# A change to a kernel

A Trainium2 kernel in raw Bass. Each change is traced through the code before it is run; then its result is given, and at the end why.

## The inputs

From the reference program:

~~~python
kernel_name = 'mk_decoder_postln_d2_seqx_r4_54d250'
~~~

The reference program's inputs, by name, type and shape:

~~~text
x: float32 [4, 1024, 256]
ctx_768: float32 [4, 77, 192]
L0_attn_w_attn: float32 [256, 768]
L0_attn_b_attn: float32 [768]
L0_attn_la_attn: float32 [256, 16]
L0_attn_lb_attn: float32 [16, 768]
L0_attn_w_proj: float32 [256, 256]
L0_attn_b_proj: float32 [256]
L0_attn_la_proj: float32 [256, 16]
L0_attn_lb_proj: float32 [16, 256]
L0_attn_kv_scale: float32 []
L0_attn_kv_zero_point: float32 []
L0_xattn_Wq: float32 [256, 256]
L0_xattn_bq: float32 [256]
L0_xattn_Wk: float32 [192, 256]
L0_xattn_bk: float32 [256]
L0_xattn_Wv: float32 [192, 256]
L0_xattn_bv: float32 [256]
L0_xattn_Wo: float32 [256, 256]
L0_xattn_bo: float32 [256]
L0_ffn_w1: float32 [1024, 256]
L0_ffn_conv_w: float32 [1024, 1, 3]
L0_ffn_conv_b: float32 [1024]
L0_ffn_w2: float32 [256, 1024]
L1_attn_A: float32 [64]
L1_attn_B_w: float32 [64, 256]
L1_attn_B_b: float32 [64]
L1_attn_C_w: float32 [256, 64]
L1_attn_C_b: float32 [256]
L1_attn_D_w: float32 [256, 256]
L1_attn_D_b: float32 [256]
L1_xattn_Wq: float32 [256, 1024]
L1_xattn_Wk: float32 [192, 1024]
L1_xattn_Wv: float32 [192, 1024]
L1_xattn_Wo: float32 [1024, 256]
L1_xattn_bo: float32 [256]
L1_ffn_ln1_g: float32 [256]
L1_ffn_ln1_b: float32 [256]
L1_ffn_w1: float32 [1024, 256]
L1_ffn_b1: float32 [1024]
L1_ffn_ln2_g: float32 [1024]
L1_ffn_ln2_b: float32 [1024]
L1_ffn_w2: float32 [256, 1024]
L1_ffn_b2: float32 [256]
~~~

## The kernel

This version passes the check below. Parts that the changes do not touch are left out, as marked.

~~~python
from contextlib import ExitStack
import numpy as np
import concourse.bass as bass
from concourse import mybir
from concourse.alu_op_type import AluOpType as ALU
F32 = mybir.dt.float32
BF16 = mybir.dt.bfloat16
ACT = mybir.ActivationFunctionType
AX = mybir.AxisListType
B, S, D = 4, 1024, 256
P = 128
NT = B * S // P
NC = S // P
KD = D // P
H0, DH0 = 16, 16
NCTX, DC = 77, 192
HID = 1024
KH = HID // P
# ... lines 19 to 21 left out
SC = H0 * NCTX
VR, VN = 112, SC // 112
BANK = 512
# ... lines 25 to 27 left out
W = S + 2
# ... lines 29 to 31 left out
    def __init__(self, nc, name):
        self.nc, self.name, self.held = nc, name, []
    def sems(self, names):
        got = [self.nc.alloc_semaphore(f"{self.name}_{n}") for n in names.split()]
        self.held += got
        return got
    def slots(self, name, n):
        return self.sems(" ".join(f"{name}{u}" for u in range(n)))
    def end(self):
        self.nc.all_engine_barrier()
        self.nc.clear_and_free_semaphores(self.held)
        self.nc.all_engine_barrier()
def decoder(nc, A, out):
    V, G, C, T, SP = nc.vector, nc.gpsimd, nc.scalar, nc.tensor, nc.sync
    top = ExitStack()
    def sb(ctx, name, shape, dt=F32):
        return ctx.enter_context(nc.sbuf_tensor(name, shape, dt))
    def ring(ctx, name, n, shape, dt=F32):
        return [sb(ctx, f"{name}{u}", shape, dt) for u in range(n)]
    PS = top.enter_context(nc.psum_tensor("PS", [P, 8 * BANK], F32))
    def bank(i, n=1):
        return PS[:, i * BANK:(i + n) * BANK]
    X = sb(top, "X", [P, NT, D])
    ident = sb(top, "ident", [P, P])
# ... lines 56 to 61 left out
        at = (i % B) * S + (i // B) * P
        return slice(at, at + P)
    def row(name):
        return A[name].partition_broadcast(P)
# ... lines 66 to 71 left out
        def __init__(self, st, ctx, name, width, n=4):
            self.n, self.k, self.w = n, -(-width // BANK), min(BANK, width)
            self.six = ring(ctx, f"{name}_six", n, [P, 2, 6])
            self.mv, self.ve = ring(ctx, f"{name}_mv", n, [P, 2]), ring(ctx, f"{name}_ve", n, [P, 1])
            self.rs = ring(ctx, f"{name}_rs", n, [P, 1])
            self.stats_done, self.aggr_done, self.ve_done, self.rstd_done = st.sems(
                f"{name}_stats {name}_aggr {name}_ve {name}_rstd")
# ... lines 79 to 97 left out
        def __init__(self, st, ctx, name, n=4):
            self.n = n
            self.amax, self.qs = ring(ctx, f"{name}_amax", n, [P, 1]), ring(ctx, f"{name}_qs", n, [P, 1])
            self.max_done, self.level_done, self.inv_done, self.scaled_done = st.sems(
                f"{name}_max {name}_level {name}_inv {name}_scaled")
# ... lines 103 to 118 left out
    st = Stage(nc, "init")
# ... lines 120 to 123 left out
        G.affine_select(out=ident[:, :], in_=ident[:, :], compare_op=ALU.not_equal, fill=1.0,
                        base=0, pattern=[[-1, P]], channel_multiplier=1).then_inc(i_ident, 1)
# ... lines 126 to 133 left out
    mid = ExitStack()
# ... lines 135 to 145 left out
        ctx, st = ExitStack(), Stage(nc, "qkv")
        w = sb(ctx, "wqkv", [P, KD, 3 * D])
        bqk, bv = sb(ctx, "bqk", [P, 4]), sb(ctx, "bv", [P, D])
# ... lines 149 to 156 left out
        tr, xT_done, qk_mm, v_mm, q32_done, hi_done, r1_done, mid_done, lo_done = st.sems("tr xT qk_mm v_mm q32 hi r1 mid lo")
# ... lines 158 to 308 left out
    def self_attention():
        ctx, st = ExitStack(), Stage(nc, "attn")
        R, QUADS, PAIRS, BEHIND = 7, NT // 2, NT, 14
# ... lines 312 to 323 left out
        ROWS = [(0, 0, 1, 0), (1, 0, 2, 1), (2, 0, 3, 2), (3, 0, 4, 3), (4, 0, 4, 4), (4, 4, 1, 8),
# ... lines 325 to 327 left out
        NR, NK = len(ROWS), len(KEYS)
# ... lines 329 to 529 left out
        def pool():
            G.memset(maskw[:, :], 0.0).then_inc(m_zero, 1)
            G.wait_ge(m_zero, 1)
            G.affine_select(out=maskw[:, BANK - P:], in_=maskw[:, BANK - P:], compare_op=ALU.is_ge, fill=NEG,
                            base=0, pattern=[[-1, P]], channel_multiplier=1).then_inc(m_made, 1)
            G.memset(maskf[:, :], 0.0).then_inc(m_zero, 1)
            G.wait_ge(m_zero, 2)
            G.affine_select(out=maskf[:, :], in_=maskf[:, :], compare_op=ALU.is_ge, fill=NEG,
                            base=0, pattern=[[1, P]], channel_multiplier=-1).then_inc(m_made, 1)
            G.wait_ge(m_made, 2)
            G.tensor_scalar(maskk[:, :], maskf[:, :], 1.0, 0.0, ALU.mult, ALU.add).then_inc(m_made, 1)
            def negated(i):
# ... lines 542 to 555 left out
                G.tensor_scalar(out_[:, :, 2, :], n_[:, :, :], 1.0, 0.0, ALU.mult, ALU.add).then_inc(neg, 1)
# ... lines 557 to 560 left out
        sp()
        pe()
        act()
        dve()
        pool()
# ... lines 566 to 574 stand in the diff
            self.part, self.sum, self.inv = (sb(ctx, f"{self.name}_{x}", [P, 1]) for x in ("part", "sum", "inv"))
            n = self.name
            self.w_in, self.summed, self.scaled, self.inv_done, self.low, self.high, self.wb_done, self.turned, self.copied = st.sems(
                f"{n}_in {n}_summed {n}_scaled {n}_inv {n}_low {n}_high {n}_wb {n}_turned {n}_copied")
        def half(self, store, u):
            flat = store[:, :].rearrange("p (h n) -> p h n", h=2)
            return flat[:, u, :]
        def sp(self):
            if self.behind:
                SP.wait_ge(self.behind.wb_done, 2)
            SP.dma_start(self.raw[:, :].rearrange("p (k n) -> p k n", n=self.cols),
                         self.dram.rearrange("(k p) n -> p k n", p=P)).then_inc(self.w_in, 16)
# ... lines 587 to 627 left out
        def act(self, s):
            k = s - self.first
            if k == 1:
                C.wait_ge(self.turned, 1)
                C.copy(self.sum[:, :], bank(3)[:, 0:1]).then_inc(self.copied, 1)
            if 10 <= k < 14:
                C.wait_ge(self.turned, k - 8)
                C.copy(self.wT[:, :, :].rearrange("p a b -> p (a b)")[:, (k - 10) * BANK:(k - 9) * BANK],
                       bank(3)[:, 0:D].bitcast(BF16)).then_inc(self.copied, 1)
    class Recurrence:
        def __init__(self, ctx):
            self.BU = self.ST = sb(ctx, "ST", [P, 2, S])
            self.aexp, self.bb = sb(ctx, "aexp", [P, 1]), sb(ctx, "bb", [P, 1])
            self.BwT, self.CwT = sb(ctx, "BwT", [P, KD, STATE]), sb(ctx, "CwT", [P, D])
            self.DwT, self.cd = sb(ctx, "DwT", [P, KD, D]), sb(ctx, "cd", [P, D])
            self.zero = sb(ctx, "zero", [P, 1])
            self.st, self.t = Stage(nc, "rec"), 0
            self.fed, self.step = self.st.sems("fed step")
# ... lines 646 to 655 left out
        def host(self, st, ctx, first):
            self.first = first
            self.bw, self.cwt = sb(ctx, "bw", [STATE, D]), sb(ctx, "cwt", [P, KD, 2, STATE])
            self.dw, self.db = sb(ctx, "dw", [P, KD, D]), sb(ctx, "db", [P, D])
            self.w_in, self.turned, self.copied = st.sems("rec_in rec_turned rec_copied")
# ... lines 661 to 670 left out
        def dve(self, s):
            if s == self.first:
                V.memset(self.zero[:, :], 0.0)
                V.wait_ge(self.w_in, 160)
                V.tensor_add(self.cd[:, :], self.cd[:, :], self.db[:, :])
# ... lines 676 to 687 left out
        def pe_free(self, s):
            if 0 <= s - self.first < 4:
                T.wait_ge(self.copied, s - self.first + 1)
        def act(self, s):
            k, of = s - self.first, bank(3)[:, 0:D]
            if 0 <= k < 4:
                C.wait_ge(self.turned, k + 1)
                if k == 0:
                    C.activation(self.aexp[:, :], self.aexp[:, :], ACT.Exp)
                    C.copy(self.BwT[:, :, :], of[:, 0:P].rearrange("p (k n) -> p k n", k=KD)).then_inc(self.copied, 1)
                elif k == 1:
# ... lines 699 to 933 stand in the diff
        PLACE = {0: 0, 1: 1, 6: 2, 2: 3, 3: 4, 7: 5, 4: 6, 5: 7}
        def __init__(self):
            self.ctx = ph = ExitStack()
            self.L, self.nblk, self.wdt = "L0_xattn_", KD, 2 * NCTX
# ... lines 938 to 943 left out
            self.bo, self.bcol = sb(ph, L + "bo", [P, D]), sb(ph, L + "bcol", [P, 3, KD])
            self.KX, self.VB = sb(ph, L + "KX", [P, KD, B, 4 * NCTX]), sb(ph, L + "VB", [VR, nm, B, 32])
            self.wq, self.wo = sb(ph, L + "wq", [P, KD, D]), sb(ph, L + "wo", [P, KD, D])
        def prepare(self):
            L, wdt, bcol, KX, VB, meets = self.L, self.wdt, self.bcol, self.KX, self.VB, self.meets
            st, pre = Stage(nc, L + "pre"), ExitStack()
            ctx_s, ctxT = sb(pre, L + "ctx", [NCTX, B, DC]), sb(pre, L + "ctxT", [P, 2, B * NCTX])
            wk, wv = sb(pre, L + "wk", [P, 2, D]), sb(pre, L + "wv", [P, 2, D])
            kT, vT = sb(pre, L + "kT", [P, KD, B * NCTX]), sb(pre, L + "vT", [P, KD, B * NCTX])
            hm, two, four = sb(pre, L + "hm", [P, 8]), sb(pre, L + "two", [P, 2]), sb(pre, L + "four", [P, 4])
            VX = ring(pre, L + "VX", 2, [P, KD, VR + wdt + VR])
            cw, TURNED = ((0, P), (1, DC - P)), ((0, 1, 6, 7), (2, 3, 4, 5))
            ctx_in, k_in, v_in, w_in, hm_step, of_done, turned, ctxT_done = st.sems("ctx_in k_in v_in w_in hm of turned ctxT")
            k_proj, k_done, v_proj, v_done, zeroed, vx_done, v_tr, v_copy = st.sems("k_proj k_done v_proj v_done zeroed vx v_tr v_copy")
            def sp():
# ... lines 959 to 970 left out
            def pool():
                G.memset(hm[:, :], 1.0).then_inc(hm_step, 1)
                G.wait_ge(hm_step, 1)
                G.affine_select(out=hm[:, :], in_=hm[:, :], compare_op=ALU.is_ge, fill=0.0, base=0,
                                pattern=[[-16, 8]], channel_multiplier=1).then_inc(hm_step, 1)
                G.wait_ge(hm_step, 2)
                G.affine_select(out=hm[:, :], in_=hm[:, :], compare_op=ALU.is_ge, fill=0.0,
                                base=15, pattern=[[16, 8]], channel_multiplier=-1).then_inc(hm_step, 1)
# ... lines 979 to 1037 left out
            def act():
                for k, n in cw:
                    C.wait_ge(turned, 1)
                    C.copy(ctxT[0:n, k, :], bank(k)[0:n, 0:B * NCTX]).then_inc(ctxT_done, 1)
                for b in range(B):
                    C.wait_ge(v_tr, 4 * (b + 1))
                    for g in range(4):
                        n0, n = self.of_g[g][0], len(self.of_g[g])
                        C.copy(VB[:, n0:n0 + n, b, :], bank(TURNED[b % 2][g])[0:VR, 0:32 * n].rearrange("p (n d) -> p n d", d=32)).then_inc(v_copy, 1)
# ... lines 1047 to 1053 left out
    def cross_layer0(XQ, RS, w1, w2, R):
        x = PairedCross()
        x.prepare()
        ctx, st = x.ctx, Stage(nc, "cross0")
        nblk, bo, bcol = x.nblk, x.bo, x.bcol
# ... lines 1059 to 1083 left out
        def sp():
            w1.sp()
            R.sp()
            for i in range(NT):
                if i == 16:
                    w2.sp()
                if i >= 3:
                    SP.wait_ge(c_xn, i - 2)
                SP.dma_start(cx[i % 3][:, :], x_rows[tokens(i), :]).then_inc(x_in[i % 3], 16)
# ... lines 1093 to 1231 left out
        def act():
            tb = bank(3)[:, D:2 * D].bitcast(BF16)
            for j in range(LAST + 1):
# ... lines 1235 to 1260 left out
                if on(f):
# ... lines 1262 to 1264 left out
                    for q in range(nblk):
                        last = C.activation(qT[f % 2][:, q * P:(q + 1) * P], bank(3)[:, q * P:(q + 1) * P], ACT.Identity,
                                            bias=bcol[:, 0, q:q + 1], scale=1.0)
# ... lines 1268 to 1271 left out
        def pool():
            for j in range(LAST + 1):
# ... lines 1274 to 1293 left out
                w2.pool(j)
        sp()
        pe()
        dve()
        act()
# ... lines 1299 to 1305 stand in the diff
        h, c0, g = ring(ctx, "f_h", 3, [P, KH, HW]), ring(ctx, "f_c0", 2, [P, KH, P]), ring(ctx, "f_g", 2, [P, KH, P])
        tmp, hq, hqT = ring(ctx, "f_tmp", 2, [P, HID]), ring(ctx, "f_hq", 2, [P, HID], BF16), ring(ctx, "f_hqT", 2, [P, HID], BF16)
        y, xT, ds = ring(ctx, "f_y", 2, [P, D]), ring(ctx, "f_xT", 2, [P, D]), ring(ctx, "f_ds", 4, [P, 1])
        conv_in, conv_ready, f_mm, f_h, f_cm, f_cC, f_cL, f_cR, f_silu = st.sems(
# ... lines 1310 to 1315 stand in the diff
        def sp():
# ... lines 1317 to 1322 stand in the diff
            for j in range(NT + 4):
                a, c, d = j, j - 3, j - 4
                if on(d):
# ... lines 1326 to 1328 left out
                    transposes(hq[d % 2], bank(6).bitcast(BF16), KH).then_inc(f_hqtr, 1)
                if on(c):
                    T.wait_ge(f_silu, c + 1)
                    if c >= 1:
                        T.wait_ge(qF.scaled_done, c)
                    transposes(g[c % 2][:, :, :].rearrange("p k n -> p (k n)"), bank(4, 2), KH).then_inc(f_gtr, 1)
# ... lines 1335 to 1343 stand in the diff
                        T.wait_ge(f_h, a)
                    for q in range(KH):
                        at = (q // 3) * BANK + (q % 3) * HW
                        for k in range(KD):
# ... lines 1348 to 1357 stand in the diff
                        last = T.matmul(bank(3)[rows(d), D:D + P], R.BwT[:, k, :], xT[d % 2][:, k * P:(k + 1) * P],
# ... lines 1359 to 1364 stand in the diff
            def tap(i, k, src, dst):
                for q in range(KH):
                    last = V.scalar_tensor_tensor(dst[i % 2][:, q, :], h[i % 3][:, q, k:k + P], cw[:, q, k:k + 1],
                                                  src[i % 2][:, q, :], ALU.mult, ALU.add)
                return last
            for j in range(NT + 4):
                a, b, c, d = j, j - 2, j - 3, j - 4
                if on(d):
# ... lines 1373 to 1375 left out
                    V.tensor_copy(hqT[d % 2][:, :], bank(6).bitcast(BF16)).then_inc(f_hqT, 1)
# ... lines 1377 to 1379 left out
                if on(b):
                    V.wait_ge(f_cC, b + 1)
                    if b >= 2:
                        V.wait_ge(f_gtr, b - 1)
# ... lines 1384 to 1390 stand in the diff
                    V.wait_ge(f_y, d + 1)
                    nF.dve_stats(d, y[d % 2])
                if on(c):
# ... lines 1394 to 1399 left out
                if on(d):
                    nF.dve_apply(d, X[:, d, :], y[d % 2][:, :]).then_inc(f_xn, 1)
# ... lines 1402 to 1419 left out
                if on(d):
                    V.wait_ge(f_bmm, d + 1)
                    V.tensor_scalar(R.BU[rows(d), (d % B) // 2, (d // B) * P:(d // B) * P + P], bank(3)[rows(d), D:D + P],
                                    R.bb[rows(d), :], None, ALU.add).then_inc(R.fed, 1)
                if on(c):
                    V.tensor_scalar(ds[c % 4][:, :], qF.amax[c % 4][:, :], w2.scale[:, :], None, ALU.mult).then_inc(f_ds, 1)
        def act():
            for j in range(NT + 4):
                b = j - 2
                if j >= 8:
                    R.act_states(9)
# ... lines 1431 to 1436 stand in the diff
            for j in range(NT + 4):
                m, d = j - 1, j - 4
                if on(m):
# ... lines 1440 to 1444 left out
                    G.tensor_tensor(c0[m % 2][:, :, :], h[m % 3][:, :, 1:P + 1], cw[:, :, 1:2].broadcast_to([P, KH, P]), ALU.mult).then_inc(f_cm, 1)
                    G.wait_ge(f_cm, m + 1)
# ... lines 1447 to 1452 stand in the diff
        act()
# ... lines 1454 to 1464 stand in the diff
        pT = ring(ctx, "l_pT", 2, [VR, VN * P])
        i_tr, i_xT, i_mm, i_xb, i_y, i_xn = st.sems("i_tr i_xT i_mm i_xb i_y i_xn")
        d_tr, d_xT, d_xb, d_sc, d_mx, d_sub, d_exp, d_den, d_rden, d_p, d_ptr, d_pT, d_mm, d_y, d_xn = st.sems(
# ... lines 1468 to 1479 left out
        def sp():
            w1.sp()
            w2.sp()
        def pe():
            for j in range(LAST + 1):
# ... lines 1485 to 1491 left out
                if on(sc):
# ... lines 1493 to 1495 left out
                    for c0 in range(0, SC, BANK):
                        end = min(c0 + BANK, SC)
# ... lines 1498 to 1537 left out
        def dve():
            for j in range(LAST + 1):
# ... lines 1540 to 1561 left out
                if on(o):
# ... lines 1563 to 1568 left out
                    nD.dve_apply(o, X[:, o, :], xb[o % 4][:, :]).then_inc(d_xn, 1)
                w1.dve(j)
                w2.dve(j)
        def act():
            for j in range(LAST + 1):
                c, sc, f, p = j - 1, j - 4, j - 3, j - 5
                R.act_states(3)
# ... lines 1576 to 1582 stand in the diff
                        C.wait_ge(d_sc, f - 1)
                    C.copy(xT[f % 2][:, :], bank(3)[:, 0:D]).then_inc(d_xT, 1)
                R.act_states(3)
# ... lines 1586 to 1596 left out
        def pool():
            for j in range(LAST + 1):
# ... lines 1599 to 1608 left out
                if on(f):
# ... lines 1610 to 1612 left out
                    G.tensor_tensor(xb[f % 4][:, :], X[:, f, :], bo[:, :], ALU.add).then_inc(d_xb, 1)
# ... lines 1614 to 1617 left out
        sp()
        pe()
        dve()
        act()
        pool()
# ... lines 1623 to 1629 stand in the diff
        bh, bo = sb(ctx, "j_bh", [P, HID]), sb(ctx, "j_bo", [P, D])
        up, down = sb(ctx, "j_up", [P, 1]), sb(ctx, "j_down", [P, 1])
# ... lines 1632 to 1638 stand in the diff
            "vec_in consts ln lg lb xb ds tr xqT mm h gelu")
        j_l2g, j_l2b, j_t2, j_ds2, j_hqtr, j_hqT, j_mm2, n_y, n_xn = st.sems(
            "l2g l2b t2 ds2 hqtr hqT mm2 y xn")
        out_st = st.slots("out_st", 4)
        n1, n2, n3 = Norm(st, ctx, "n1", D), Norm(st, ctx, "n2", HID), Norm(st, ctx, "n3", D)
# ... lines 1644 to 1646 left out
        def sp():
            for d, n in ((g1_, "ln1_g"), (b1_, "ln1_b"), (g2_, "ln2_g"), (b2_, "ln2_b"), (bh, "b1"), (bo, "b2")):
                SP.dma_start(d[:, :], row("L1_ffn_" + n)).then_inc(vec_in, 16)
            for i in range(NT):
                SP.wait_ge(n_xn, i + 1)
                SP.dma_start(out_rows[tokens(i), :], xn[i % 4][:, :]).then_inc(out_st[i % 4], 16)
            for u in range(4):
                SP.wait_ge(out_st[u], 16 * (NT // 4))
# ... lines 1655 to 1765 left out
        def pool():
            G.wait_ge(vec_in, 96)
            for j in range(NT + 6):
# ... lines 1769 to 1781 left out
                if on(a):
                    G.wait_ge(j_lg, a + 1)
                    G.tensor_tensor(l1[a % 4][:, :], l1[a % 4][:, :], b1_[:, :], ALU.add).then_inc(j_lb, 1)
# ... lines 1785 to 1789 left out
        st.end()
        ctx.close()
    project_qkv()
# ... lines 1793 to 1808 stand in the diff
INPUTS = ["x", "ctx_768", "L0_attn_w_attn", "L0_attn_b_attn", "L0_attn_la_attn", "L0_attn_lb_attn", "L0_attn_w_proj",
          "L0_attn_b_proj", "L0_attn_la_proj", "L0_attn_lb_proj", "L0_attn_kv_scale", "L0_attn_kv_zero_point",
          "L0_xattn_Wq", "L0_xattn_bq", "L0_xattn_Wk", "L0_xattn_bk", "L0_xattn_Wv", "L0_xattn_bv", "L0_xattn_Wo",
          "L0_xattn_bo", "L0_ffn_w1", "L0_ffn_conv_w", "L0_ffn_conv_b", "L0_ffn_w2", "L1_attn_A", "L1_attn_B_w",
# ... lines 1813 to 1830 left out
~~~

## The check

Each version is built for the chip and then run in the instruction-level simulator with its race detector on. The run must end, and the outputs must be finite and agree with the reference within bounds. A version can fail by a data race, a semaphore race, a deadlock, NaN or inf, wrong values, a read of memory that it has not written, or a refusal by the build. The simulator fills memory that was never written with NaN and refuses most reads of bytes that still belong to an earlier tile.

## Change 1, to the kernel above

~~~diff
--- before.py
+++ after.py
@@ -566,9 +566,9 @@
         st.end()
         ctx.close()
     class Ternary:
-        def __init__(self, ctx, name, dram, rows, cols):
+        def __init__(self, ctx, name, dram, rows, cols, wT=None):
             self.name, self.dram, self.rows, self.cols = name, dram, rows, cols
-            self.wT = sb(ctx, name, [P, cols // P, rows], BF16)
+            self.wT = sb(ctx, name, [P, cols // P, rows], BF16) if wT is None else wT
             self.scale = sb(ctx, name + "_scale", [P, 1])
         def host(self, st, ctx, first, raw, rounded, behind=None):
             self.first, self.raw, self.wb, self.behind = first, raw, rounded, behind
@@ -699,235 +699,173 @@
                     C.copy(self.CwT[:, :], of).then_inc(self.copied, 1)
                 else:
                     C.copy(self.DwT[:, k - 2, :], of).then_inc(self.copied, 1)
-    class Cross:
-        def __init__(self, layer):
-            self.L = f"L{layer}_xattn_"
-            self.narrow = layer == 0
-            self.dh = 16 if self.narrow else 64
-            self.nblk, self.hb = H0 * self.dh // P, P // self.dh
-            self.wdt, self.inner = self.hb * NCTX, H0 * self.dh
-            self.meets = [(i, j) for i in range(VN) for j in range(self.nblk)
-                          if j * self.wdt < (i + 1) * VR and (j + 1) * self.wdt > i * VR]
-            self.ctx = ph = ExitStack()
-            L, nblk = self.L, self.nblk
-            self.bo, self.hm, self.bcol = sb(ph, L + "bo", [P, D]), sb(ph, L + "hm", [P, self.hb]), sb(ph, L + "bcol", [P, 3, nblk])
-            if self.narrow:
-                self.KX = sb(ph, L + "KX", [P, nblk, B, self.wdt])
-                self.VB = sb(ph, L + "VB", [VR, len(self.meets), B, P])
-                self.wq = sb(ph, L + "wq", [P, KD, self.inner])
-                self.wo = sb(ph, L + "wo", [P, nblk, D])
+    class WideCross:
+        FIRST, PROJ, PIECES = 1, 3, 11
+        PAD = VR
+        def __init__(self, ctx, M):
+            self.L, self.dh, self.nblk, self.hb, self.wdt, self.inner = "L1_xattn_", 64, 8, 2, 2 * NCTX, 1024
+            self.M = M
+            self.VW = sb(ctx, self.L + "VW", [VR, VN, B, D])
+            self.ctxT, self.hm = sb(ctx, self.L + "ctxT", [P, 2, B * NCTX]), sb(ctx, self.L + "hm", [P, 2])
+            self.cw = ((0, P), (1, DC - P))
+            self.blocks = [sorted({112 * i // self.wdt, (112 * i + 111) // self.wdt}) for i in range(VN)]
+            self.units = [[(t // VN, t % VN) for t in (2 * u, 2 * u + 1)] for u in range(VN * B // 2)]
+            self.need = [sorted({8 * b + j for b, i in unit for j in self.blocks[i]}) for unit in self.units]
+            self.last = [max(u for u, n in enumerate(self.need) if e in n) for e in range(8 * B)]
+            self.fresh = [[e for e in n if all(e not in m for m in self.need[:u])] for u, n in enumerate(self.need)]
+        def host(self, st, ctx):
+            L = self.L
+            self.w, self.vT = sb(ctx, L + "w", [P, 2 * self.inner]), sb(ctx, L + "vT", [P, self.nblk, B * NCTX])
+            self.VX = sb(ctx, L + "VX", [P, 3, 384])
+            self.ctx_s = self.VX[0:NCTX, 0:2, :].rearrange("p a n -> p (a n)").rearrange("p (b c) -> p b c", b=B)
+            self.wv, self.wo = self.w[:, :].rearrange("p (k n) -> p k n", k=2), self.w[:, :].rearrange("p (k n) -> p k n", k=8)
+            self.ctx_in, self.w_in, self.o_in, self.made, self.read, self.hm_step, self.zeroed, self.filled = st.sems(
+                "x_ctx x_wv x_wo x_made x_read x_hm x_zeroed x_filled")
+        def unit(self, j):
+            k = j - self.FIRST
+            if 0 <= k < 2:
+                return "turn", k
+            if 2 <= k < 2 + self.nblk:
+                return "values", k - 2
+            if 2 + self.nblk <= k < 2 + self.nblk + len(self.units):
+                return "pieces", k - 2 - self.nblk
+            return None, 0
+        def sp(self):
+            SP.dma_start(self.ctx_s, A["ctx_768"].rearrange("b k c -> k b c")).then_inc(self.ctx_in, 16)
+            for k, n in self.cw:
+                SP.dma_start(self.wv[0:n, k, :], A[self.L + "Wv"][k * P:k * P + n, :]).then_inc(self.w_in, 16)
+            SP.wait_ge(self.made, 2 + self.nblk)
+            SP.dma_start(self.wo, A[self.L + "Wo"].rearrange("(k p) n -> p k n", p=P)).then_inc(self.o_in, 16)
+        def dve_heads(self):
+            for h in range(2):
+                for e in range(2):
+                    V.memset(self.hm[64 * h:64 * h + 64, e:e + 1], float(e == h)).then_inc(self.hm_step, 1)
+        def pe(self, j):
+            kind, n = self.unit(j)
+            if kind is None:
+                return
+            if j > self.FIRST:
+                T.wait_ge(self.read, j - self.FIRST)
+            if kind == "turn":
+                T.wait_ge(self.ctx_in, 16)
+                k, m = self.cw[n]
+                for b in range(B):
+                    last = T.transpose(bank(7)[0:m, b * NCTX:(b + 1) * NCTX], self.ctx_s[:, b, k * P:k * P + m], ident[0:NCTX, 0:NCTX])
+            elif kind == "values":
+                T.wait_ge(self.w_in, 32)
+                for k, m in self.cw:
+                    last = T.matmul(bank(7)[:, 0:B * NCTX], self.wv[0:m, k, n * P:(n + 1) * P], self.ctxT[0:m, k, :], start=k == 0, stop=k == 1)
             else:
-                self.M = sb(ph, L + "M", [P, KD, B, SC])
-                self.VW = sb(ph, L + "VW", [VR, VN, B, D])
-        def prepare(self, act_more):
-            self.act_more = act_more
-            pre = ExitStack()
-            self.ctxT = sb(pre, self.L + "ctxT", [P, 2, B * NCTX])
-            self.kT = sb(pre, self.L + "kT", [P, self.nblk, B * NCTX])
-            if not self.narrow:
-                self.wo = sb(pre, self.L + "wo", [P, self.nblk, D])
-            self.keys()
-            self.values()
-            pre.close()
-        def expand(self, dst, b, j0, j1):
-            n = j1 - j0
-            return V.tensor_mul(
-                dst.rearrange("p j (h k) -> p j h k", h=self.hb),
-                self.kT[:, j0:j1, b * NCTX:(b + 1) * NCTX].unsqueeze(2).broadcast_to([P, n, self.hb, NCTX]),
-                self.hm[:, :].unsqueeze(1).unsqueeze(3).broadcast_to([P, n, self.hb, NCTX]))
-        def keys(self):
-            L, nblk, hb, wdt, dh, narrow = self.L, self.nblk, self.hb, self.wdt, self.dh, self.narrow
-            inner, hm, bcol, ctxT, kT = self.inner, self.hm, self.bcol, self.ctxT, self.kT
+                T.wait_ge(self.o_in, 16)
+                T.wait_ge(self.filled, self.need[n][-1] + 1)
+                for x, (b, i) in enumerate(self.units[n]):
+                    for e in self.blocks[i]:
+                        at = self.PAD + VR * i - self.wdt * e
+                        last = T.matmul(bank(7)[0:VR, x * D:(x + 1) * D], self.VX[:, (8 * b + e) % 3, at:at + VR], self.wo[:, e, :],
+                                        start=e == self.blocks[i][0], stop=e == self.blocks[i][-1])
+            last.then_inc(self.made, 1)
+        def act(self, j):
+            kind, n = self.unit(j)
+            if kind is None:
+                return
+            C.wait_ge(self.made, j - self.FIRST + 1)
+            if kind == "turn":
+                m = self.cw[n][1]
+                last = C.copy(self.ctxT[0:m, n, :], bank(7)[0:m, 0:B * NCTX])
+            elif kind == "values":
+                last = C.copy(self.vT[:, n, :], bank(7)[:, 0:B * NCTX])
+            else:
+                (b, i), (b1, i1) = self.units[n]
+                if b == b1:
+                    last = C.copy(self.VW[:, i:i + 2, b, :], bank(7)[0:VR, :].rearrange("p (a d) -> p a d", a=2))
+                else:
+                    C.copy(self.VW[:, i, b, :], bank(7)[0:VR, 0:D])
+                    last = C.copy(self.VW[:, i1, b1, :], bank(7)[0:VR, D:2 * D])
+            last.then_inc(self.read, 1)
+        def pool(self, j):
+            kind, n = self.unit(j)
+            if kind == "values" and n == 0:
+                G.wait_ge(self.made, 2)
+                G.memset(self.VX[:, :, :], 0.0).then_inc(self.zeroed, 1)
+            kind, n = self.unit(j + 1)
+            if kind == "pieces":
+                if n == 0:
+                    G.wait_ge(self.hm_step, 4)
+                    G.wait_ge(self.zeroed, 1)
+                    G.wait_ge(self.read, 2 + self.nblk)
+                for e in self.fresh[n]:
+                    b, k = e // 8, e % 8
+                    if e >= 3:
+                        G.wait_ge(self.made, 2 + self.nblk + self.last[e - 3] + 1)
+                    G.tensor_tensor(self.VX[:, e % 3, self.PAD:self.PAD + self.wdt].rearrange("p (h k) -> p h k", h=2),
+                                    self.vT[:, k, b * NCTX:(b + 1) * NCTX].unsqueeze(1).broadcast_to([P, 2, NCTX]),
+                                    self.hm[:, :].unsqueeze(2).broadcast_to([P, 2, NCTX]), ALU.mult).then_inc(self.filled, 1)
+        def keys(self, act_more, bo):
+            L, nblk, wdt, inner, hm, ctxT = self.L, self.nblk, self.wdt, self.inner, self.hm, self.ctxT
             st, pre = Stage(nc, L + "keys"), ExitStack()
-            ctx_s, wk = sb(pre, L + "ctx", [NCTX, B, DC]), sb(pre, L + "wk", [P, 2, inner])
-            if narrow:
-                wq = self.wq
-            else:
-                wq = sb(pre, L + "wq", [P, KD, inner])
-                wqT, KXs = sb(pre, L + "wqT", [P, KD, inner]), ring(pre, L + "KXs", 2, [P, nblk, wdt])
-            cw = ((0, P), (1, DC - P))
-            ctx_in, w_in, k_in = st.sems("ctx_in w_in k_in")
-            zeroed, hm_step, turned, ctxT_done, proj, proj_done = st.sems("zeroed hm turned ctxT proj proj_done")
-            wq_tr, wqT0, wqT1, kx_done, m_mm, m_copy0, m_copy1 = st.sems("wq_tr wqT0 wqT1 kx m_mm m_copy0 m_copy1")
-            loads = 5 if narrow else 2
+            kT, wk, wq = sb(pre, L + "kT", [P, nblk, B * NCTX]), sb(pre, L + "wk", [P, 2, inner]), sb(pre, L + "wq", [P, KD, inner])
+            wqT, KXs = sb(pre, L + "wqT", [P, KD, inner]), ring(pre, L + "KXs", 2, [P, nblk, wdt])
+            k_in, w_in, proj, proj_done, wq_tr, wqT_done, kx_done, m_mm, m_copy0, m_copy1 = st.sems(
+                "k_in w_in proj proj_done wq_tr wqT kx m_mm m_copy0 m_copy1")
             def sp():
-                SP.dma_start(ctx_s[:, :, :], A["ctx_768"].rearrange("b k c -> k b c")).then_inc(ctx_in, 16)
-                for k, n in cw:
+                for k, n in self.cw:
                     SP.dma_start(wk[0:n, k, :], A[L + "Wk"][k * P:k * P + n, :]).then_inc(k_in, 16)
-                if narrow:
-                    with nc.allow_non_contiguous_dma("three bias vectors"):
-                        for i, n in enumerate(("bq", "bk", "bv")):
-                            SP.dma_start(bcol[:, i, :], A[L + n].rearrange("(k p) -> p k", p=P)).then_inc(k_in, 16)
                 SP.dma_start(wq[:, :, :], A[L + "Wq"].rearrange("(k p) n -> p k n", p=P)).then_inc(w_in, 16)
-                SP.dma_start(self.wo[:, :, :], A[L + "Wo"].rearrange("(k p) n -> p k n", p=P)).then_inc(w_in, 16)
-                SP.dma_start(self.bo[:, :], row(L + "bo")).then_inc(w_in, 16)
-                SP.wait_ge(w_in, 48)
-            def pool():
-                G.memset(hm[:, :], 1.0).then_inc(hm_step, 1)
-                G.wait_ge(hm_step, 1)
-                G.affine_select(out=hm[:, :], in_=hm[:, :], compare_op=ALU.is_ge, fill=0.0, base=0,
-                                pattern=[[-dh, hb]], channel_multiplier=1).then_inc(hm_step, 1)
-                G.wait_ge(hm_step, 2)
-                G.affine_select(out=hm[:, :], in_=hm[:, :], compare_op=ALU.is_ge, fill=0.0,
-                                base=dh - 1, pattern=[[dh, hb]], channel_multiplier=-1).then_inc(hm_step, 1)
+                SP.dma_start(bo[:, :], row(L + "bo")).then_inc(w_in, 16)
+                SP.wait_ge(w_in, 32)
             def pe():
-                T.wait_ge(ctx_in, 16)
-                for k, n in cw:
-                    for b in range(B):
-                        last = T.transpose(bank(k)[0:n, b * NCTX:(b + 1) * NCTX], ctx_s[:, b, k * P:k * P + n],
-                                           ident[0:NCTX, 0:NCTX])
-                last.then_inc(turned, 1)
-                T.wait_ge(ctxT_done, 2)
-                T.wait_ge(k_in, 16 * loads)
+                T.wait_ge(k_in, 32)
                 for j in range(nblk):
-                    for k, n in cw:
-                        last = T.matmul(bank(j)[:, 0:B * NCTX], wk[0:n, k, j * P:(j + 1) * P], ctxT[0:n, k, :],
-                                        start=k == 0, stop=k == 1)
+                    for k, n in self.cw:
+                        last = T.matmul(bank(j)[:, 0:B * NCTX], wk[0:n, k, j * P:(j + 1) * P], ctxT[0:n, k, :], start=k == 0, stop=k == 1)
                     last.then_inc(proj, 1)
-                if not narrow:
-                    T.wait_ge(proj_done, nblk)
-                    T.wait_ge(w_in, 48)
+                T.wait_ge(w_in, 32)
+                for k in range(KD):
+                    T.wait_ge(proj_done, 2 * k + 2)
+                    for j in range(nblk):
+                        last = T.transpose(bank(2 * k, 2)[:, j * P:(j + 1) * P], wq[:, k, j * P:(j + 1) * P], ident[:, :])
+                    last.then_inc(wq_tr, 1)
+                T.wait_ge(wqT_done, KD)
+                T.wait_ge(proj_done, nblk)
+                for b in range(B):
+                    T.wait_ge(kx_done, b + 1)
                     for k in range(KD):
+                        if b >= 1:
+                            T.wait_ge((m_copy0, m_copy1)[k], b)
                         for j in range(nblk):
-                            last = T.transpose(bank(2 * k, 2)[:, j * P:(j + 1) * P], wq[:, k, j * P:(j + 1) * P], ident[:, :])
-                        last.then_inc(wq_tr, 1)
-                    T.wait_ge(wqT0, 1)
-                    T.wait_ge(wqT1, 1)
-                    for b in range(B):
-                        T.wait_ge(kx_done, b + 1)
-                        for k in range(KD):
-                            if b >= 1:
-                                T.wait_ge((m_copy0, m_copy1)[k], b)
-                            for j in range(nblk):
-                                at = (4 * k + j // 3) * BANK + (j % 3) * wdt
-                                last = T.matmul(PS[:, at:at + wdt], wqT[:, k, j * P:(j + 1) * P], KXs[b % 2][:, j, :], start=True, stop=True)
-                            last.then_inc(m_mm, 1)
-            def spread(copy, b, k):
-                copy(self.M[:, k, b, 0:6 * wdt].rearrange("p (a n) -> p a n", a=2),
-                     bank(4 * k, 2).rearrange("p (a n) -> p a n", a=2)[:, :, 0:3 * wdt])
-                return copy(self.M[:, k, b, 6 * wdt:], bank(4 * k + 2)[:, 0:2 * wdt])
+                            at = (4 * k + j // 3) * BANK + (j % 3) * wdt
+                            last = T.matmul(PS[:, at:at + wdt], wqT[:, k, j * P:(j + 1) * P], KXs[b % 2][:, j, :], start=True, stop=True)
+                        last.then_inc(m_mm, 1)
+            def expand(b):
+                return V.tensor_mul(KXs[b % 2][:, :, :].rearrange("p j (h k) -> p j h k", h=2),
+                                    kT[:, :, b * NCTX:(b + 1) * NCTX].unsqueeze(2).broadcast_to([P, nblk, 2, NCTX]),
+                                    hm[:, :].unsqueeze(1).unsqueeze(3).broadcast_to([P, nblk, 2, NCTX]))
+            def spread(b, k):
+                V.tensor_copy(self.M[:, k, b, 0:6 * wdt].rearrange("p (a n) -> p a n", a=2),
+                              bank(4 * k, 2).rearrange("p (a n) -> p a n", a=2)[:, :, 0:3 * wdt])
+                return V.tensor_copy(self.M[:, k, b, 6 * wdt:], bank(4 * k + 2)[:, 0:2 * wdt])
             def dve():
-                if not narrow:
-                    V.memset(bcol[:, :, :], 0.0).then_inc(zeroed, 1)
-                    V.wait_ge(zeroed, 1)
                 for j in range(nblk):
                     V.wait_ge(proj, j + 1)
-                    V.tensor_scalar(kT[:, j, :], bank(j)[:, 0:B * NCTX], bcol[:, 1, j:j + 1],
-                                    float(dh) ** -0.5, ALU.add, ALU.mult).then_inc(proj_done, 1)
+                    V.tensor_scalar(kT[:, j, :], bank(j)[:, 0:B * NCTX], 0.125, None, ALU.mult).then_inc(proj_done, 1)
                 V.wait_ge(proj_done, nblk)
-                V.wait_ge(hm_step, 3)
-                if narrow:
-                    for b in range(B):
-                        self.expand(self.KX[:, :, b, :], b, 0, nblk)
-                else:
-                    self.expand(KXs[0][:, :, :], 0, 0, nblk).then_inc(kx_done, 1)
-                    V.wait_ge(wq_tr, 1)
-                    V.tensor_copy(wqT[:, 0, :], bank(0, 2)).then_inc(wqT0, 1)
-                    V.wait_ge(wq_tr, 2)
-                    V.tensor_copy(wqT[:, 1, :], bank(2, 2)).then_inc(wqT1, 1)
-                    for b in range(B):
-                        if b + 1 < B:
-                            if b >= 1:
-                                V.wait_ge(m_mm, 2 * b)
-                            self.expand(KXs[(b + 1) % 2][:, :, :], b + 1, 0, nblk).then_inc(kx_done, 1)
-                        V.wait_ge(m_mm, 2 * b + 1)
-                        spread(V.tensor_copy, b, 0).then_inc(m_copy0, 1)
-                        V.wait_ge(m_mm, 2 * b + 2)
-                        spread(V.tensor_copy, b, 1).then_inc(m_copy1, 1)
-            def act():
-                for k, n in cw:
-                    C.wait_ge(turned, 1)
-                    C.copy(ctxT[0:n, k, :], bank(k)[0:n, 0:B * NCTX]).then_inc(ctxT_done, 1)
-                self.act_more(60)
-            sp()
-            pool()
-            pe()
-            dve()
-            act()
-            st.end()
-            pre.close()
-        def values(self):
-            L, nblk, wdt, narrow, inner, meets, ctxT, kT, wo = (
-                self.L, self.nblk, self.wdt, self.narrow, self.inner, self.meets, self.ctxT, self.kT, self.wo)
-            st, pre = Stage(nc, L + "values"), ExitStack()
-            wv = sb(pre, L + "wv", [P, 2, inner])
-            cw = ((0, P), (1, DC - P))
-            halves = []
-            for h in range(2):
-                mine = [(n, i, j) for n, (i, j) in enumerate(meets) if 6 * h <= i < 6 * h + 6]
-                j0, k = mine[0][2], mine[-1][2] + 1 - mine[0][2]
-                halves.append((mine, j0, k, sb(pre, f"{L}VX{h}", [P, k * (k + 1) * wdt])))
-            v_in, zeroed, proj, proj_done, vx_done, v_mm, v_copy0, v_copy1 = st.sems(
-                "v_in zeroed proj proj_done vx v_mm v_copy0 v_copy1")
-            def sp():
-                for k, n in cw:
-                    SP.dma_start(wv[0:n, k, :], A[L + "Wv"][k * P:k * P + n, :]).then_inc(v_in, 16)
-            def pe():
-                T.wait_ge(v_in, 32)
-                for j in range(nblk):
-                    for k, n in cw:
-                        last = T.matmul(bank(j)[:, 0:B * NCTX], wv[0:n, k, j * P:(j + 1) * P], ctxT[0:n, k, :],
-                                        start=k == 0, stop=k == 1)
-                    last.then_inc(proj, 1)
-                T.wait_ge(proj_done, nblk)
+                expand(0).then_inc(kx_done, 1)
+                for k in range(KD):
+                    V.wait_ge(wq_tr, k + 1)
+                    V.tensor_copy(wqT[:, k, :], bank(2 * k, 2)).then_inc(wqT_done, 1)
                 for b in range(B):
-                    for h in range(2):
-                        mine, j0, k, vx = halves[h]
-                        VX3 = vx[:, 0:k * k * wdt].rearrange("p (j n) -> p j n", n=k * wdt)
-                        T.wait_ge(vx_done, 2 * b + h + 1)
+                    if b + 1 < B:
                         if b >= 1:
-                            T.wait_ge((v_copy0, v_copy1)[h], b)
-                        if narrow:
-                            for at, (n, i, j) in enumerate(mine):
-                                col = 4 * h * BANK + at * P
-                                last = T.transpose(PS[0:VR, col:col + P],
-                                                   VX3[:, j - j0, i * VR - j0 * wdt:(i + 1) * VR - j0 * wdt], ident[:, :])
-                        else:
-                            for i in sorted({i for _, i, _ in mine}):
-                                js = [j for _, a, j in mine if a == i]
-                                col = 4 * h * BANK + (i - 6 * h) * D
-                                for j in js:
-                                    last = T.matmul(PS[0:VR, col:col + D],
-                                                    VX3[:, j - j0, i * VR - j0 * wdt:(i + 1) * VR - j0 * wdt], wo[:, j, :],
-                                                    start=j == js[0], stop=j == js[-1])
-                        last.then_inc(v_mm, 1)
-            def collect(copy, b, h):
-                mine = halves[h][0]
-                first, n, w_ = (mine[0][0], len(mine), P) if narrow else (6 * h, min(6, VN - 6 * h), D)
-                dst = self.VB if narrow else self.VW
-                return copy(dst[:, first:first + n, b, :],
-                            PS[0:VR, 4 * h * BANK:4 * h * BANK + n * w_].rearrange("p (a b) -> p a b", b=w_))
-            def dve():
-                for *_, vx in halves:
-                    last = V.memset(vx[:, :], 0.0)
-                last.then_inc(zeroed, 1)
-                V.wait_ge(zeroed, 1)
-                for j in range(nblk):
-                    V.wait_ge(proj, j + 1)
-                    V.tensor_scalar(kT[:, j, :], bank(j)[:, 0:B * NCTX], self.bcol[:, 2, j:j + 1], None, ALU.add).then_inc(proj_done, 1)
-                V.wait_ge(proj_done, nblk)
-                for b in range(B):
-                    for h in range(2):
-                        mine, j0, k, vx = halves[h]
-                        if b >= 1:
-                            V.wait_ge(v_mm, 2 * b + h - 1)
-                        blocks = vx[:, :].rearrange("p (j n) -> p j n", n=(k + 1) * wdt)[:, :, 0:wdt]
-                        self.expand(blocks, b, j0, j0 + k).then_inc(vx_done, 1)
-                    V.wait_ge(v_mm, 2 * b + 1)
-                    collect(V.tensor_copy, b, 0).then_inc(v_copy0, 1)
-                    if not narrow:
-                        V.wait_ge(v_mm, 2 * b + 2)
-                        collect(V.tensor_copy, b, 1).then_inc(v_copy1, 1)
-            def act():
-                if narrow:
-                    for b in range(B):
-                        C.wait_ge(v_mm, 2 * b + 2)
-                        collect(C.copy, b, 1).then_inc(v_copy1, 1)
-                self.act_more(60)
+                            V.wait_ge(m_mm, 2 * b)
+                        expand(b + 1).then_inc(kx_done, 1)
+                    V.wait_ge(m_mm, 2 * b + 1)
+                    spread(b, 0).then_inc(m_copy0, 1)
+                    V.wait_ge(m_mm, 2 * b + 2)
+                    spread(b, 1).then_inc(m_copy1, 1)
             sp()
             pe()
             dve()
-            act()
+            act_more(90)
             st.end()
             pre.close()
     class PairedCross:
@@ -1299,7 +1237,7 @@
         pool()
         st.end()
         ctx.close()
-    def ffn0_and_recurrence(R, XQ, RS, w1, w2):
+    def ffn0_and_recurrence(R, XQ, RS, w1, w2, wide):
         ctx, st = ExitStack(), Stage(nc, "ffn0")
         cw, cb = sb(ctx, "f_cw", [P, KH, 3]), sb(ctx, "f_cb", [P, KH])
         HW = P + 2
@@ -1310,6 +1248,7 @@
             "conv_in conv_ready mm h cm cC cL cR silu")
         f_gtr, f_hq, f_ds, f_hqtr, f_hqT, f_mm2, f_y, f_xn, f_xtr, f_xT, f_bmm = st.sems(
             "gtr hq ds hqtr hqT mm2 y xn xtr xT bmm")
+        wide.host(st, ctx)
         qF, nF = Quant(st, ctx, "qF"), Norm(st, ctx, "nF", D)
         def on(i):
             return 0 <= i < NT
@@ -1317,6 +1256,7 @@
             with nc.allow_non_contiguous_dma("convolution weights"):
                 SP.dma_start(cw[:, :, :], A["L0_ffn_conv_w"].rearrange("(j p) a k -> p j (a k)", p=P)).then_inc(conv_in, 16)
                 SP.dma_start(cb[:, :], A["L0_ffn_conv_b"].rearrange("(j p) -> p j", p=P)).then_inc(conv_in, 16)
+            wide.sp()
         def rows(i):
             return slice(64 * (i % 2), 64 * (i % 2) + 64)
         def pe():
@@ -1335,9 +1275,9 @@
                 if on(d):
                     T.wait_ge(f_hqT, d + 1)
                     if d >= 1:
-                        T.wait_ge(f_y, d)
+                        T.wait_ge(R.fed, d)
                     for k in range(KH):
-                        last = T.matmul(bank(7)[:, 0:D], hqT[d % 2][:, k * P:(k + 1) * P], w2.wT[:, k, :], start=k == 0, stop=k == KH - 1)
+                        last = T.matmul(bank(3)[:, 0:D], hqT[d % 2][:, k * P:(k + 1) * P], w2.wT[:, k, :], start=k == 0, stop=k == KH - 1)
                     last.then_inc(f_mm2, 1)
                 if on(a):
                     if a >= 1:
@@ -1348,10 +1288,9 @@
                             last = T.matmul(PS[:, at:at + HW], w1.wT[:, k, q * P:(q + 1) * P],
                                             XQ[:, k, a % B, (a // B) * P:(a // B) * P + HW], start=k == 0, stop=k == KD - 1)
                     last.then_inc(f_mm, 1)
+                wide.pe(j)
                 if on(d):
                     T.wait_ge(f_xn, d + 1)
-                    if d >= 1:
-                        T.wait_ge(R.fed, d)
                     transposes(X[:, d, :], bank(3), KD).then_inc(f_xtr, 1)
                     T.wait_ge(f_xT, d + 1)
                     for k in range(KD):
@@ -1359,6 +1298,7 @@
                                         start=k == 0, stop=k == KD - 1)
                     last.then_inc(f_bmm, 1)
         def dve():
+            wide.dve_heads()
             V.wait_ge(conv_in, 32)
             V.tensor_scalar(cw[:, :, :], cw[:, :, :], w1.scale[:, :], None, ALU.mult).then_inc(conv_ready, 1)
             V.wait_ge(conv_ready, 1)
@@ -1384,7 +1324,7 @@
                     tap(b, 0, c0, g).then_inc(f_cL, 1)
                 if on(d):
                     V.wait_ge(f_mm2, d + 1)
-                    V.scalar_tensor_tensor(y[d % 2][:, :], bank(7)[:, 0:D], ds[d % 4][:, :], X[:, d, :], ALU.mult, ALU.add).then_inc(f_y, 1)
+                    V.scalar_tensor_tensor(y[d % 2][:, :], bank(3)[:, 0:D], ds[d % 4][:, :], X[:, d, :], ALU.mult, ALU.add).then_inc(f_y, 1)
                 if on(c):
                     qF.dve_level(c)
                 if on(d):
@@ -1431,6 +1371,7 @@
                 if on(b):
                     C.wait_ge(f_cR, b + 1)
                     C.activation(g[b % 2][:, :, :], g[b % 2][:, :, :], ACT.Silu).then_inc(f_silu, 1)
+                wide.act(j)
                 if j >= 8:
                     R.act_states(9)
         def pool():
@@ -1447,6 +1388,7 @@
                     G.tensor_tensor(c0[m % 2][:, :, :], c0[m % 2][:, :, :], cb[:, :].unsqueeze(2).broadcast_to([P, KH, P]), ALU.add).then_inc(f_cC, 1)
                 if on(d):
                     nF.pool_rstd(d)
+                wide.pool(j)
         sp()
         pe()
         dve()
@@ -1454,11 +1396,11 @@
         pool()
         st.end()
         ctx.close()
-    def cross_layer1(R, w1, w2):
-        x = Cross(1)
-        x.prepare(R.act_states)
-        ctx, st = x.ctx, Stage(nc, "cross1")
-        bo = x.bo
+    def cross_layer1(R, w1, w2, x):
+        ctx = ExitStack()
+        bo = sb(ctx, "L1_xattn_bo", [P, D])
+        x.keys(R.act_states, bo)
+        st = Stage(nc, "cross1")
         ib, iT = ring(ctx, "i_xb", 2, [P, D]), ring(ctx, "i_xT", 2, [P, D])
         xT, xb, s = ring(ctx, "l_xT", 2, [P, D]), ring(ctx, "l_xb", 4, [P, D]), ring(ctx, "l_s", 4, [P, SC])
         mx, den = ring(ctx, "l_mx", 4, [P, H0]), ring(ctx, "l_den", 4, [P, H0])
@@ -1576,7 +1518,7 @@
                 if on(c):
                     C.wait_ge(i_tr, c + 1)
                     C.copy(iT[c % 2][:, :], bank(7)[:, 0:D]).then_inc(i_xT, 1)
-                R.act_states(5)
+                R.act_states(6)
                 if on(f):
                     C.wait_ge(d_tr, f + 1)
                     if f >= 2:
@@ -1623,7 +1565,7 @@
         st.end()
         R.st.end()
         ctx.close()
-    def ffn1(w1, w2):
+    def ffn1(w1, w2, store):
         ctx, st = ExitStack(), Stage(nc, "ffn1")
         g1_, b1_ = sb(ctx, "j_g1", [P, D]), sb(ctx, "j_b1", [P, D])
         g2_, b2_ = sb(ctx, "j_g2", [P, HID]), sb(ctx, "j_b2", [P, HID])
@@ -1632,7 +1574,7 @@
         xb, l1 = ring(ctx, "j_xb", 6, [P, D]), ring(ctx, "j_l1", 4, [P, D])
         ds, ds2 = ring(ctx, "j_ds", 4, [P, 1]), ring(ctx, "j_ds2", 4, [P, 1])
         t1, xqT = ring(ctx, "j_t1", 2, [P, D]), ring(ctx, "j_xqT", 2, [P, D], BF16)
-        h, hn = ring(ctx, "j_h", 3, [P, HID]), ring(ctx, "j_hn", 3, [P, HID])
+        h, hn = [[store[:, (3 * m + u) * HID:(3 * m + u + 1) * HID] for u in range(3)] for m in range(2)]
         t2, hqT = ring(ctx, "j_t2", 2, [P, HID]), ring(ctx, "j_hqT", 2, [P, HID], BF16)
         y, xn = ring(ctx, "j_y", 2, [P, D]), ring(ctx, "j_xn", 4, [P, D])
         vec_in, consts, j_ln, j_lg, j_lb, j_xb, j_ds, j_tr, j_xqT, j_mm, j_h, j_gelu = st.sems(
@@ -1793,16 +1735,20 @@
     self_attention()
     qkv.close()
     R = Recurrence(mid)
-    quant = ExitStack()
-    XQ, RS = sb(quant, "XQ", [P, KD, B, W], BF16), sb(quant, "RS", [P, B, W])
-    f1, f2 = Ternary(quant, "f_w1T", A["L0_ffn_w1"], HID, D), Ternary(quant, "f_w2T", A["L0_ffn_w2"], D, HID)
+    nx, nw = KD * B * W // 2, HID * D // P // 2
+    Q = sb(mid, "Q", [P, nx + B * W + 2 * nw])
+    XQ = Q[:, 0:nx].bitcast(BF16).rearrange("p (k b w) -> p k b w", k=KD, b=B)
+    RS = Q[:, nx:nx + B * W].rearrange("p (b w) -> p b w", b=B)
+    weights = Q[:, nx + B * W:].bitcast(BF16).rearrange("p (a n) -> p a n", a=2)
+    f1 = Ternary(mid, "f_w1T", A["L0_ffn_w1"], HID, D, weights[:, 0, :].rearrange("p (k n) -> p k n", k=KD))
+    f2 = Ternary(mid, "f_w2T", A["L0_ffn_w2"], D, HID, weights[:, 1, :].rearrange("p (k n) -> p k n", k=KH))
     cross_layer0(XQ, RS, f1, f2, R)
-    ffn0_and_recurrence(R, XQ, RS, f1, f2)
-    quant.close()
     late = ExitStack()
+    wide = WideCross(late, Q[:, 0:KD * B * SC].rearrange("p (k b n) -> p k b n", k=KD, b=B))
+    ffn0_and_recurrence(R, XQ, RS, f1, f2, wide)
     j1, j2 = Ternary(late, "j_w1T", A["L1_ffn_w1"], HID, D), Ternary(late, "j_w2T", A["L1_ffn_w2"], D, HID)
-    cross_layer1(R, j1, j2)
-    ffn1(j1, j2)
+    cross_layer1(R, j1, j2, wide)
+    ffn1(j1, j2, Q)
     late.close()
     mid.close()
     top.close()
~~~

### Trace

1. The hunks in order.
- `Ternary`: optional `wT` view.
- `Cross` becomes `WideCross`: `host`, `unit`, `sp`, `dve_heads`, `pe`, `act`, `pool` run inside ffn0 on PSUM bank 7; `keys` is its own stage.
- ffn0: `wide.host`, `wide.sp`; the `w2` product moves from bank 7 to bank 3 columns 0:256. Its wait becomes `R.fed >= d`, and the later `R.fed` wait goes.
- cross1: `x.keys`, `act_states` 5 to 6.
- ffn1: `h`, `hn` are slices of `store`.
- Driver: one tensor `Q` holds XQ, RS, both weights, later M, later h/hn; `late` opens before ffn0.

2. Sizes of `Q`. nx = 2*4*1026/2 = 4104, RS 4104, nw = 1024*256/128/2 = 1024, so the width is 10256 fp32. `weights` is 2048 fp32 = 4096 bf16, 2048 per half: 2x1024 for f1 and 8x256 for f2, both matching the old shapes. M needs 2*4*1232 = 9856 and h/hn need 6*1024 = 6144, so both fit. M is first written in `keys`, after ffn0's `st.end()` barriers; h/hn come after cross1's `st.end()`. j1/j2 are allocated separately in `late`. No live view overlaps another.

3. Does ffn0 still fit? In bytes per partition: X and ident 33280. Recurrence is about 12900 (ST 8192, BwT about 512 if STATE is 64, CwT 1024, DwT 2048, cd 1024, small ones). Q 41024. VW 11*4*256*4 = 45056, ctxT 2464. The ffn0 rings: h 12480, c0, g and tmp 24576, hq and hqT 8192, y and xT 4096, cw/cb 128. wide: w 8192, vT 9856, VX 4608. Small norm/quant rings about 1000. The sum is about 207970 against about 208 KiB = 212992, leaving about 5000. Small allocations in left-out lines cannot be seen, but the printed ones fit.

4. Other stages. `keys`: 87264 + 47552 + j1/j2 8256 + bo 1024 + 44288 = about 188400. cross1 gains ctxT 2464 and Q minus M, 1600, about 4 KiB over before; its printed rings bring it to about 186 KB, with the Ternary staging on hidden lines perhaps 12 KB more. ffn1 is about 193 KB. The allocation order stays nested: mid, late, ctx, pre.

5. Bank 3 in ffn0. At d=0 (j=4) PE writes columns 0:256; DVE reads after `f_mm2 >= 1` and signals `f_y`. Could `transposes(X..., bank(3))` overwrite or collide? PE waits `f_xn >= d+1`, and DVE issues that from `dve_apply`, behind its own `f_y` wait. The transpose is consumed before `f_xT`, then the B product goes to columns 256:384 and DVE reads it and increments `R.fed`. At d=1 PE waits `R.fed >= 1` before mm2, so that reader is finished; d=31 waits for 31. The removed second `R.fed` wait is implied by the earlier one. Each `start` comes after the previous group in the bank is complete.

6. Schedule of `WideCross`. FIRST=1: turns j=1,2; values j=3..10; 22 pieces j=11..32; the loop reaches 35, so all are run. PE waits `read >= j-1`, ACT waits `made >= j`, so bank 7 alternates strictly. PE at j=3 waits `read >= 2`, which covers both ctxT copies. In pieces the two column groups are opened one after the other, so the second `start` clears bits of a finished group only.

7. Aliases in `VX` and `w`. ctx_s is 77 partitions by 2*384 = 768 = 4*192. The Pool memset at j=3 waits `made >= 2`, after both turns. The Wo DMA waits `made >= 10`, after the eighth values unit, so wv has been read; PE waits `o_in` 16 before pieces. wv needs `w_in` 32, the full total of its two DMAs.

8. Are the windows in bounds? at = 112 + 112i - 154e. Overlap requires 112i - 154e between -111 and 153, so at is 1..265 and the end is at most 377, under 384. Data lies at 112:266 with zeros around it, written by the memset. Block lists: 0:{0}, 1:{0,1}, 2:{1,2}, 3:{2}, 4:{2,3}, 5:{3,4}, 6:{4,5}, 7:{5}, 8:{5,6}, 9:{6,7}, 10:{7}.

9. Do three slots suffice? Needs: u0 {0,1}, u1 {1,2}, u2 {2,3,4}, u3 {4,5}, u4 {5,6,7}, u5 {7,8}, u6 {8,9,10}, u8 {11,12,13}. No unit holds both e and e-3. For u2, e=3 waits `made >= 11` and e=4 waits `made >= 12`, units 0 and 1, both before u2. PE waits `filled >= need[-1]+1`, and fresh entries come in ascending order without gaps. The last entry e=31 belongs to b=3.

10. Deadlock question. Pool at j fills the unit for PE j+1 and waits at most on `wide.pe(j)`. `wide.pe(j)` needs ACT j-1 and Pool j-1. ACT j waits on `made` from PE j, which stands ahead of PE's `f_xn` and `f_xT` waits; Pool's `pool_rstd(d)` precedes `wide.pool(j)`. At j=10 Pool waits `read >= 10`, given by ACT 10 from PE 10, which needs nothing behind that Pool wait. No cycle in printed lines.

11. hm. Four DVE memsets put 1 where the column equals the partition half, equal to the old affine result; Pool waits `hm_step >= 4`. Start partitions 0 and 64 with 64 rows. vT is covered by `read >= 10`. Pool has only SBUF operands, and the write-after-write against its own memset is held by `zeroed`.

12. `keys`. Transposes for k=0 write banks 0,1 after `proj_done >= 2`; k=1 banks 2,3 after 4. M products use banks 0-2 and 4-6, after `wqT_done >= 2` and `proj_done >= 8`. expand(b+1) waits `m_mm >= 2b`, so KXs of b-1 is free; PE for b waits `m_copy >= b`. The constant 0.125 is 64**-0.5, and the old biases were memset to zero, so values hold.

13. States pacing. Before cross1's loop the count falls from 120 to 90, then each iteration adds one more. If tile i needs 128*(i//4+1) states, the tight point is about j=29: about 30 extra against 30 fewer. With an integer rate large enough for the old code (23 or more gives 1042), the new one gives 1041, still above 1024. The remaining calls are left out.

14. Weighing. No printed line leaves an access unordered. The riskiest new access is the shared VX ring, closed by `G.wait_ge(self.made, 2 + self.nblk + self.last[e - 3] + 1)`. Residual doubt is the SBUF room in ffn0 and the state pacing. The forecast is a pass.

Verdict before the run: it passes the check (chance of passing: 82 in 100).

### Result

The version passed the check. It also gave the right result on a Trainium2 chip.

## Why change 1 passed

A near version failed with a data race:

~~~text
RaceCondition: Serialization hazard (Pool instruction with Q7 core 0 writing SBUF partitions 64-79 then Pool instruction with Q7 core 4 writing SBUF partitions 64-79): the earlier instruction is Pool instruction #465 and engine Pool is only synchronized with Pool instructions through #463 when the current instruction issues; two Q7 cores both reading, or both writing, the same 16 SBUF partitions at the same time can corrupt data and hang the Pool engine (seen on trn2 hardware). Make the Pool engine wait for the earlier instruction's completion before it issues the current one.
Earlier instruction:
[cut]
~~~

From that version to this one:

~~~diff
--- before.py
+++ after.py
@@ -737,4 +737,8 @@
             SP.wait_ge(self.made, 2 + self.nblk)
             SP.dma_start(self.wo, A[self.L + "Wo"].rearrange("(k p) n -> p k n", p=P)).then_inc(self.o_in, 16)
+        def dve_heads(self):
+            for h in range(2):
+                for e in range(2):
+                    V.memset(self.hm[64 * h:64 * h + 64, e:e + 1], float(e == h)).then_inc(self.hm_step, 1)
         def pe(self, j):
             kind, n = self.unit(j)
@@ -781,10 +785,4 @@
         def pool(self, j):
             kind, n = self.unit(j)
-            if kind == "turn" and n == 0:
-                for h in range(2):
-                    G.memset(self.hm[:, h:h + 1], 0.0).then_inc(self.hm_step, 1)
-                G.wait_ge(self.hm_step, 2)
-                for h in range(2):
-                    G.memset(self.hm[64 * h:64 * h + 64, h:h + 1], 1.0).then_inc(self.hm_step, 1)
             if kind == "values" and n == 0:
                 G.wait_ge(self.made, 2)
@@ -1301,4 +1299,5 @@
                     last.then_inc(f_bmm, 1)
         def dve():
+            wide.dve_heads()
             V.wait_ge(conv_in, 32)
             V.tensor_scalar(cw[:, :, :], cw[:, :, :], w1.scale[:, :], None, ALU.mult).then_inc(conv_ready, 1)
~~~

The easiest place to break is `hm`, whose columns are filled on half the partitions. `dve_heads` keeps it right: four `V.memset` calls on `self.hm[64 * h:64 * h + 64, e:e + 1]` run on DVE, and Pool only reads `hm` after `G.wait_ge(self.hm_step, 4)`.

The near version filled the halves with Pool. For h=1, `G.memset(self.hm[64 * h:64 * h + 64, h:h + 1], 1.0)` starts at partition 64, so Q7 core 0 writes partitions 64-79. A later Pool instruction starting at partition 0 gives those partitions to core 4. `G.wait_ge(self.hm_step, 2)` covered only the two full-height memsets, which fits "synchronized ... through #463". Instruction #465 is the h=1 memset: core 0 writes partitions 64-79 only from a start of 64, and the race is gone once the Pool memsets of `hm`, one of which starts there, are removed. The later one is likely the next full-height Pool write, in the ffn0 loop at j=2; the message is cut before naming it. `hm_step` was next awaited only before the pieces.

The deciding rule comes from the message: two cores writing the same 16 partitions need a Pool wait, whatever the columns. The skill page supports only that consecutive Pool instructions are no barrier between cores. Every Pool operand printed in the new code starts at partition 0, so the core map does not shift.

The VX ring holds as well: its refill waits on `self.last[e - 3]`.

The trace in hindsight. The forecast was right. Step 11 came nearest: it checked the DVE writes at partitions 0 and 64 and the `hm_step >= 4` wait, but never asked what those writes would risk on Pool without a wait after them, so the core hazard was not seen. Step 9 closes the VX reuse, and its need lists recount correctly. Step 13 leaned on calls left out: "1042" and "1041" come from no printed lines. Step 10 rested partly on hidden waits, and steps 3 and 4 on hidden allocations. The result settles the SBUF room, the state pacing and the absence of a deadlock.

To carry over. When Pool instructions with different start partitions touch the same partitions, check that a Pool wait on the earlier one's completion stands between them, even if their columns differ; a start of 64 gives partitions 64-79 to core 0 instead of core 4.
